# A change to a kernel

A Trainium2 kernel in raw Bass. Each change is traced through the code before it is run; then its result is given, and at the end why.

## The inputs

The reference program's inputs, by name, type and shape:

~~~text
L0_attn_x: float32 [8, 512, 128]
L0_attn_W_qkv: float32 [128, 384]
L0_ffn_gate_weight: float32 [32, 128]
L0_ffn_e_score_correction_bias: float32 [32]
L0_ffn_experts_gate_up: float32 [32, 128, 128]
L0_ffn_experts_down: float32 [32, 128, 64]
L0_ffn_shared_gate_w: float32 [128, 128]
L0_ffn_shared_up_w: float32 [128, 128]
L0_ffn_shared_down_w: float32 [128, 128]
L1_attn_q_w: float32 [128, 128]
L1_attn_q_b: float32 [128]
L1_attn_k_w: float32 [128, 128]
L1_attn_k_b: float32 [128]
L1_attn_v_w: float32 [128, 128]
L1_attn_v_b: float32 [128]
L1_attn_o_w: float32 [128, 128]
L1_attn_o_b: float32 [128]
L1_attn_qn_scale: float32 [128]
L1_attn_kn_scale: float32 [128]
L1_ffn_w_gate: int32 [384, 128]
L1_ffn_w_up: int32 [384, 128]
L1_ffn_w_down: int32 [128, 384]
~~~

## The kernel

This version passes the check below. Parts that the changes do not touch are left out, as marked.

~~~python
import math
from contextlib import ExitStack
import concourse.bass as bass
from concourse import mybir
F32 = mybir.dt.float32
F32R = mybir.dt.float32r
BF16 = mybir.dt.bfloat16
U32 = mybir.dt.uint32
I32 = mybir.dt.int32
ALU = mybir.AluOpType
ACT = mybir.ActivationFunctionType
AX = mybir.AxisListType
# ... lines 13 to 17 left out
HD = P // H
HG = 4
NG = H // HG
CT = P // HG
PARTS = 3
PAIRS = 6
# ... lines 24 to 30 left out
E = 32
# ... lines 32 to 43 left out
FB = 3
LATE = 8
HH = H // 2
# ... lines 47 to 61 left out
TURNS = [t for n in range(S1_N) for t in [g for g, at in GUEST_AT.items() if at == n] + [n]]
BANK = {t: i % FB for i, t in enumerate(TURNS)}
def exists(turn, b):
    if not isinstance(b, int):
        return True
    if isinstance(turn, int):
# ... lines 68 to 74 left out
def turn_before(turn, b):
    order = TURNS[:TURNS.index(turn)]
    for back in range(2):
        for t in reversed(order):
            if BANK[t] == BANK[turn] and exists(t, b - back):
# ... lines 80 to 87 left out
def is_first(b):
    return isinstance(b, int) and b == 0
def is_last(b):
    return isinstance(b, int) and b == NB - 1
def layernorm_buffers(ctx, nc, name):
    def sb(n, shape):
        return ctx.enter_context(nc.sbuf_tensor(f"{name}_{n}", shape, F32))
    def sem(n):
        return ctx.enter_context(nc.semaphore(f"{name}_{n}"))
    return {"st": sb("st", [P, NT, 6]), "mv": sb("mv", [P, NT, 2]), "ve": sb("ve", [P, NT]),
            "rstd": sb("rstd", [P, NT]), "gate": sb("gate", [P, 1]),
            "dve": sem("ln_dve"), "pool": sem("ln_pool"), "centred": sem("ln_centred"), "x_done": sem("x_done")}
def layernorm_stats(nc, dve, ln, b, y):
# ... lines 101 to 103 left out
    nc.vector.memset(ln["gate"][:, :], 0.0)
# ... lines 105 to 130 left out
def write_pairs(sp, scratch, parts, n, done):
    dst = scratch.rearrange("r p t -> p r t")
    for k in range(2):
        src = parts[:, n, 0:2, :] if n == 0 else parts[:, n, 1 + k:2 + k, :].broadcast_to([P, 2, T])
        sp.dma_start(dst[:, 2 * k:2 * k + 2, :], src).then_inc(done, 16)
    sp.dma_start(dst[:, 4:6, :], parts[:, n, 0:3:2, :]).then_inc(done, 16)
def read_pairs(sp, scratch, dst, grp, done):
    for i in range(2):
        src = bass.AP(tensor=scratch.tensor, offset=(i * HH + 2 * grp) * T, ap=[[H * T, QKR], [1, 2 * T]])
        sp.dma_start(dst[HALF * i:HALF * i + QKR, 2 * grp:2 * grp + 2, :], src).then_inc(done, 16)
def split_in_parts(eng, ops, src, rest, parts, k, split, parts_done, zero=None):
    first, last = (0, 2) if k % 2 == 0 else (2, 0)
    def copy(dst, a):
        if zero is None:
            return ops.tensor_copy(dst, a)
        return ops.tensor_tensor(dst, a, zero, ALU.add)
    copy(parts[:, first, :], src).then_inc(split, 1)
    eng.wait_ge(split, 3 * k + 1)
    ops.tensor_tensor(rest, src, parts[:, first, :], ALU.subtract).then_inc(split, 1)
    eng.wait_ge(split, 3 * k + 2)
    copy(parts[:, 1, :], rest).then_inc(split, 1)
    eng.wait_ge(split, 3 * k + 3)
    ops.tensor_tensor(parts[:, last, :], rest, parts[:, 1, :], ALU.subtract).then_inc(parts_done, 1)
# ... lines 154 to 164 left out
def attention0(nc, g, x_t, w_qkv, load_more, more_in):
    X, ident = g["X"], g["ident"]
    scratch = [[nc.dram_tensor(f"parts_{n}{i}", [PAIRS, P, T], BF16).ap() for i in range(2)] for n in "qk"]
    with ExitStack() as ctx:
        def sb(name, shape, dt=F32):
            return ctx.enter_context(nc.sbuf_tensor("a0_" + name, shape, dt))
        def sem(name):
            return ctx.enter_context(nc.semaphore("a0_" + name))
        w = sb("w", [P, 3, P])
        xt = [sb(f"xt{i}", [P, T]) for i in range(2)]
        qk = sb("qk", [P, 2, T])
        rest = sb("rest", [P, 2, T])
        parts = sb("parts", [P, 2, PARTS, T], BF16)
        qs = [sb(f"qs{i}", [P, HH, T], BF16) for i in range(2)]
        ks = [sb(f"ks{i}", [P, HH, T], BF16) for i in range(2)]
        va = [sb(f"va{i}", [P, NT, H, CT]) for i in range(2)]
        prob = sb("prob", [P, PSLOTS, UN, T])
        osb = sb("osb", [P, 2, T])
        nmax = sb("nmax", [P, 2, 2, HH * NT // 2])
        mrest = sb("mrest", [P, 2, HH * NT // 2])
        msplit = sb("msplit", [P, 2, PARTS, HH * NT // 2], BF16)
        mparts = sb("mparts", [HH * NT * PARTS, P], BF16)
        identb = sb("identb", [P, P], BF16)
        rec = sb("rec", [P, NT, HG])
        att = sb("att", [P, NT, P])
        ln = layernorm_buffers(ctx, nc, "a0")
        ps_s = ctx.enter_context(nc.psum_tensor("a0_ps_s", [P, 2, UN, T], F32))
        ps_f = ctx.enter_context(nc.psum_tensor("a0_ps_f", [P, FB, T], F32))
        ps_o = ctx.enter_context(nc.psum_tensor("a0_ps_o", [P, T], F32))
        w_in, x_in, xt_in = sem("w_in"), g["x_in"], [sem(f"xt_in{i}") for i in range(2)]
        cleared = sem("cleared")
        q_done, k_done, v_done = sem("q_done"), sem("k_done"), sem("v_done")
        q_taken, k_taken, v_taken = sem("q_taken"), sem("k_taken"), sem("v_taken")
        split, parts_done = sem("split"), sem("parts_done")
        parts_out, fill_in, max_in = sem("parts_out"), sem("fill_in"), sem("max_in")
        stack_in = [sem(f"stack_in{i}") for i in range(NG)]
        s1_done, max_done = sem("s1_done"), sem("max_done")
        mt_done, mt_chain, mt_parts, mt_copied = (sem(f"mt_{n}") for n in ("done", "chain", "parts", "copied"))
        s2_done, exp_done, pv_done = sem("s2_done"), sem("exp_done"), sem("pv_done")
        o_taken, ot_done, rec_done, att_done, sum_done = (
            sem(n) for n in ("o_taken", "ot_done", "rec_done", "att_done", "sum_done"))
        S2_C, EXP_C, PV_C, O_C, OT_C, ATT_C = NU, 2, PSLOTS // 2, 1, 2, 1
        PARTS_C, OUT_C, MAX_C, MP_C = 2, 6 * 16, 2 * 16, 2
        def turned_max(half_no):
            return ps_f[0:HH * NT * PARTS, BANK[f"max{half_no}"], :].bitcast(BF16)[:, 0:P]
        block = ctx.enter_context(nc.Block())
        @block.sync
        def _(sp):
            def load_xt(b, p):
                sp.dma_start(xt[p][:, :], x_t[:, bass.ds(b * T, T)]).then_inc(xt_in[p], 16)
            def parts_to_dram(b, p):
# ... lines 216 to 221 stand in the diff
                for n, dst in ((0, qs), (1, ks)):
                    read_pairs(sp, scratch[n][p], dst[p], grp, stack_in[grp])
            def max_rows(b, p, half_no):
                sp.wait_ge(mt_copied, 2 * b + half_no + 1)
                for i in range(2):
                    sp.dma_start(qs[p][HALF * i + QKR:HALF * i + MXR, half_no * HH // 2:(half_no + 1) * HH // 2, :],
                                 mparts[i * PARTS * HH * NT // 2:(i + 1) * PARTS * HH * NT // 2, :]).then_inc(max_in, 16)
            def step(b, p, qk_on, front, back):
                if back:
                    max_rows(b, p, 1)
                if front and back:
                    stack(b + 1, 1 - p, NG - 1, True)
                if qk_on:
                    sp.wait_ge(v_done, b + 1)
                    load_xt(b + 2, p)
                    parts_to_dram(b + 2, p)
                if front:
                    max_rows(b + 1, 1 - p, 0)
                if qk_on:
                    sp.wait_ge(parts_out, OUT_C * (b + 3) + OUT_C)
                    for grp in range(NG - 1):
                        stack(b + 2, p, grp, True)
            load_xt(0, 0)
            sp.dma_start(w[:, :, :], w_qkv.rearrange("d (a c) -> d a c", a=3)).then_inc(w_in, 16)
            load_xt(1, 1)
            for i in range(2):
# ... lines 248 to 257 stand in the diff
            sp.wait_ge(parts_out, 2 * OUT_C + OUT_C)
            for grp in range(NG - 1):
                stack(1, 1, grp)
            load_more(sp)
            with sp.Fori(0, (NB - 2) // 2) as i:
                step(2 * i, 0, True, True, True)
                step(2 * i + 1, 1, True, True, True)
            step(NB - 2, 0, False, True, True)
            step(NB - 1, 1, False, False, True)
            more_in(sp)
        @block.scalar
        def _(act):
            def take(dst, src, ready, value, done):
                act.wait_ge(ready, value)
                nc.scalar.activation(dst, src, ACT.Copy).then_inc(done, 1)
            def take_v(b, p):
                take(va[p][:, :, :, 0:HD],
                     ps_f[:, BANK["v"], :].rearrange("p (k h d) -> p k h d", k=NT, h=H), v_done, b + 1, v_taken)
            def take_qk(b, n):
                act.wait_ge(parts_done, 2 * b + n - 1 + PARTS_C)
                take(qk[:, n, :], ps_f[:, BANK["qk"[n]], :], (q_done, k_done)[n], b + 1, (q_taken, k_taken)[n])
            def take_o(b, grp):
                act.wait_ge(ot_done, NG * b + grp - 1 + OT_C)
                take(osb[:, grp % 2, :], ps_o[:, :], pv_done, NE * b + NT * (grp + 1) + PV_C, o_taken)
            def take_max(b, half_no):
                k = 2 * b + half_no
                act.wait_ge(max_in, MAX_C * k + MAX_C)
                take(mparts[:, :], turned_max(half_no), mt_done, k + 1, mt_copied)
            def units(b, p, u0, u1, qk_on, front, back, tail):
                for u in range(u0, u1):
                    if back:
                        act.wait_ge(s2_done, NU * b + u + 1 + S2_C)
                        if u % 2 == 0:
                            act.wait_ge(pv_done, NE * b + u // 2 - PSLOTS // 2 + 1 + PV_C)
                        nc.scalar.activation(prob[:, u % PSLOTS, :, :], ps_s[:, u % 2, :, :], ACT.Exp,
                                             scale=float(P) ** -0.5).then_inc(exp_done, 1)
                    for second in range(2):
                        if second and u % 8 == 1 and (back if u > 8 else tail):
                            take_o(*((b, u // 8 - 1) if u > 8 else (b - 1, NG - 1)))
                        for t in turns_of(u, second):
                            if front and t == "v":
                                take_v(b + 1, 1 - p)
                            if qk_on and t == "q":
                                take_qk(b + 2, 0)
                            if qk_on and t == "k":
                                take_qk(b + 2, 1)
                            if front and t == "max0":
                                take_max(b + 1, 0)
                            if back and t == "max1":
# ... lines 307 to 315 stand in the diff
        def _(pe):
            pe.sem_inc(s2_done, S2_C)
            pe.sem_inc(pv_done, PV_C)
            pe.sem_inc(ot_done, OT_C)
            pe.wait_ge(w_in, 16)
            def turn_max(b, half_no):
                pe.wait_ge(mt_parts, 2 * b + half_no + 1 + MP_C)
                nc.tensor.transpose(turned_max(half_no), msplit[:, :, :, :], identb[:, :]).then_inc(mt_done, 1)
            def v_product(b, p):
                pe.wait_ge(xt_in[p], 8 * (b - p) + 16)
                for kt in range(NT):
                    mm = nc.tensor.matmul(ps_f[:, BANK["v"], kt * P:(kt + 1) * P], xt[p][:, kt * P:(kt + 1) * P],
                                          w[:, 2, :], start=True, stop=True)
                mm.then_inc(v_done, 1)
            def qk_product(b, p, n):
                pe.wait_ge(xt_in[p], 8 * (b - p) + 16)
                nc.tensor.matmul(ps_f[:, BANK["qk"[n]], :], w[:, n, :], xt[p][:, :], start=True,
                                 stop=True).then_inc((q_done, k_done)[n], 1)
            def s1(b, p, n, bank):
                h, qt = s1_place(n)
                if n % (S1_N // NG) == 0:
                    pe.wait_ge(stack_in[h // HG], 64 * (b + 1))
                nc.tensor.matmul(ps_f[:, bank, :], stack_rows(qs[p], h, QKR)[:, qt * P:(qt + 1) * P],
                                 stack_rows(ks[p], h, QKR), start=True, stop=True).then_inc(s1_done, 1)
            def free_bank(b, t):
# ... lines 341 to 344 left out
                if isinstance(t, int):
                    pe.wait_ge(max_done, S1_N * b + t - LATE + 1)
                elif t in "qk":
                    pe.wait_ge(q_taken if t == "q" else k_taken, b + 2)
# ... lines 349 to 354 left out
            def take_turn(b, p, t, qk_on, front, back, tail):
                if isinstance(t, int):
                    if back if t < LATE else front:
                        free_bank(b, t)
                        score_b, n = score_of(t, b - 1)
                        s1(score_b, 1 - p if t < LATE else p, n, BANK[t])
# ... lines 361 to 364 left out
                elif t in "qk":
                    if qk_on:
                        free_bank(b, t)
                        qk_product(b + 1, 1 - p, "qk".index(t))
# ... lines 369 to 383 left out
            def s2(b, p, u):
# ... lines 385 to 388 left out
                for i in range(UN):
                    h = grp * HG + pair * UN + i
                    mm = nc.tensor.matmul(ps_s[:, u % 2, i, :], stack_rows(ks[p], h, MXR)[:, kt * P:(kt + 1) * P],
                                          stack_rows(qs[p], h, MXR), start=True, stop=True)
# ... lines 393 to 396 left out
                    pe.wait_ge(v_taken, b + 1)
                if kt == 0:
                    pe.wait_ge(o_taken, NG * b + grp + O_C)
                pe.wait_ge(exp_done, NU * b + 2 * e + 2 + EXP_C)
                for j in range(HG):
                    mm = nc.tensor.matmul(ps_o[j * CT:(j + 1) * CT, :], va[p][:, kt, grp * HG + j, :],
                                          prob[:, (2 * e + j // UN) % PSLOTS, j % UN, :],
                                          start=(kt == 0), stop=(kt == NT - 1))
                mm.then_inc(pv_done, 1)
            def turn_o(b, grp):
                pe.wait_ge(o_taken, NG * b + grp + 1 + O_C)
                for qt in range(NT):
                    mm = nc.tensor.transpose(ps_f[:, BANK[f"o{grp}"], qt * P:(qt + 1) * P],
                                             osb[:, grp % 2, qt * P:(qt + 1) * P], ident[:, :])
                mm.then_inc(ot_done, 1)
            def units(b, p, u0, u1, qk_on, front, back, tail):
                for u in range(u0, u1):
                    if back:
                        s2(b, p, u)
                    for second in range(2):
                        if second and u % 2 and (back if u > 1 else tail):
                            if u > 1:
                                pv(b, p, u // 2 - 1)
                            else:
# ... lines 421 to 430 stand in the diff
            pe.wait_ge(cleared, 5)
            pe.wait_ge(fill_in, 4 * 16)
            walk(pe, units)
            pv(NB - 1, 1, NE - 1)
            pe.wait_ge(att_done, NG * NB - 1 + ATT_C)
            turn_o(NB - 1, NG - 1)
        @block.vector
        def _(dve):
            dve.sem_inc(max_in, MAX_C)
            dve.sem_inc(att_done, ATT_C)
            dve.wait_ge(g["consts_in"], 16)
            nc.vector.tensor_copy(identb[:, :], ident[:, :]).then_inc(cleared, 1)
            for i in range(2):
                nc.vector.memset(va[i][:, :, :, HD + 1:CT], 0.0).then_inc(cleared, 1)
                nc.vector.memset(va[i][:, :, :, HD:HD + 1], 1.0).then_inc(cleared, 1)
            def reduce_max(b, n, bank):
                h, qt = s1_place(n)
                half_no, col = h // HH, h % HH // 2 * NT + qt
                if n % (S1_N // 2) == 0:
                    dve.wait_ge(mt_parts, 2 * b + half_no - 1 + MP_C)
                dve.wait_ge(s1_done, S1_N * b + n + 1)
                nc.vector.tensor_reduce(nmax[:, half_no, h % 2, col:col + 1], ps_f[:, bank, :], AX.X, ALU.max,
                                        negate=True).then_inc(max_done, 1)
            def divide(b, grp):
                o = ps_f[:, BANK[f"o{grp}"], :].rearrange("p (k j c) -> p k j c", k=NT, c=CT)
                dve.wait_ge(ot_done, NG * b + grp + 1 + OT_C)
                dve.wait_ge(att_done, NG * b + grp + ATT_C)
                nc.vector.reciprocal(rec[:, :, :], o[:, :, :, HD]).then_inc(rec_done, 1)
                dve.wait_ge(rec_done, NG * b + grp + 1)
                dst = att[:, :, grp * HG * HD:(grp + 1) * HG * HD].rearrange("p k (j c) -> p k j c", c=HD)
                nc.vector.tensor_tensor(dst, o[:, :, :, 0:HD],
                                        rec[:, :, :].unsqueeze(3).broadcast_to([P, NT, HG, HD]),
                                        ALU.mult).then_inc(att_done, 1)
            def stats(b):
                dve.wait_ge(sum_done, b + 1)
                layernorm_stats(nc, dve, ln, b, att)
            def units(b, p, u0, u1, qk_on, front, back, tail):
                for u in range(u0, u1):
                    for second in range(2):
                        for t in turns_of(u, second):
                            if back and t in ("o0", "o1", "o2"):
                                divide(b, int(t[1]))
                            if tail and t == "o3":
                                divide(b - 1, NG - 1)
                            if tail and t == STATS_AT:
                                stats(b - 1)
                            if tail and t == NORM_AT:
                                layernorm_apply(nc, dve, g, ln, b - 1, att)
# ... lines 479 to 486 stand in the diff
            layernorm_apply(nc, dve, g, ln, NB - 1, att)
        @block.gpsimd
        def _(pool):
            pool.sem_inc(parts_done, PARTS_C)
            pool.sem_inc(parts_out, OUT_C)
            pool.sem_inc(mt_parts, MP_C)
            def split_max(b, half_no):
                k = 2 * b + half_no
                src = nmax[:, half_no, :, :]
                zero = g["zero"][:, :].unsqueeze(2).broadcast_to(list(mrest.shape))
                pool.wait_ge(mt_done, k)
                pool.wait_ge(max_done, S1_N * b + S1_N // 2 * (half_no + 1))
                nc.gpsimd.tensor_tensor(msplit[:, :, 0, :], src, zero, ALU.add).then_inc(mt_chain, 1)
                pool.wait_ge(mt_chain, 3 * k + 1)
                nc.gpsimd.tensor_tensor(mrest[:, :, :], src, msplit[:, :, 0, :], ALU.subtract).then_inc(mt_chain, 1)
                pool.wait_ge(mt_chain, 3 * k + 2)
                nc.gpsimd.tensor_tensor(msplit[:, :, 1, :], mrest[:, :, :], zero, ALU.add).then_inc(mt_chain, 1)
                pool.wait_ge(mt_chain, 3 * k + 3)
                nc.gpsimd.tensor_tensor(msplit[:, :, 2, :], mrest[:, :, :], msplit[:, :, 1, :],
                                        ALU.subtract).then_inc(mt_parts, 1)
            def add_x(b):
                pool.wait_ge(att_done, NG * (b + 1) + ATT_C)
                nc.gpsimd.tensor_tensor(att[:, :, :], att[:, :, :], X[:, b, :, :], ALU.add).then_inc(sum_done, 1)
            def split_qk(b, n):
                pool.wait_ge(parts_out, OUT_C * b + OUT_C)
                pool.wait_ge((q_taken, k_taken)[n], b + 1)
                split_in_parts(pool, nc.gpsimd, qk[:, n, :], rest[:, n, :], parts[:, n, :, :], 2 * b + n, split,
                               parts_done, g["zero"][:, :].broadcast_to([P, T]))
            def units(b, p, u0, u1, qk_on, front, back, tail):
                if u0 == 0 and back:
                    split_max(b, 1)
                if u0 == 0 and tail:
                    add_x(b - 1)
                    layernorm_pool(nc, pool, g, ln, b - 1)
                if u1 == NU and qk_on:
                    split_qk(b + 2, 0)
                    split_qk(b + 2, 1)
                if u1 == NU and front:
                    split_max(b + 1, 0)
            pool.wait_ge(x_in, 16)
            walk(pool, units)
            add_x(NB - 1)
            layernorm_pool(nc, pool, g, ln, NB - 1)
def attention1_early(ctx, nc, first, wide):
    def sem(name):
        return ctx.enter_context(nc.semaphore("a1_" + name))
    e, place = {}, first
    for name, shape, dt in (("xb", [P, NT, P], F32), ("xr", [P, NT, P], F32), ("ms", [P, NT], F32), ("rr", [P, NT], F32),
                            ("xrh", [P, T], F32R), ("xrl", [P, T], F32R), ("turned", [P, 2, T], F32),
                            ("qk", [P, 2, T], F32), ("rest", [P, T], F32), ("parts", [P, 2, PARTS, T], BF16)):
        e[name] = nc.alloc_sbuf_tensor_at("a1_" + name, shape, dt, offset=place)
        place += -(-math.prod(shape[1:]) * (2 if dt == BF16 else 4) // 32) * 32
# ... lines 539 to 545 left out
    e["scratch"] = [[nc.dram_tensor(f"parts1_{n}{i}", [PAIRS, P, T], BF16).ap() for i in range(2)] for n in "qk"]
    for name in ("w_scaled", "x_step", "x_pow", "xr_done", "xrh_done", "f_done", "f_taken", "rope_done", "split",
                 "parts_done", "parts_out"):
        e[name] = sem(name)
    e["head"] = [sem(f"head_{n}") for n in "qk"]
    e["stack_in"] = [[sem(f"stack_in{i}{j}") for j in range(NG)] for i in range(2)]
    return e
PARTS_C, OUT_C, R_C, FN = 2, 6 * 16, 1, 6
HEAD_RMS, HEAD_POW, HEAD_SCALE, HEAD_TURN, HEAD_Q, HEAD_X = 0, 2, 3, 6, 13, 17
HEAD_W = 12
class Head:
# ... lines 557 to 559 left out
    def tensor(self, pe, k):
        nc, g, e = self.nc, self.g, self.e
        f_done, f_taken, dst = e["f_done"], e["f_taken"], self.ps_t
        if k == HEAD_TURN:
            pe.wait_ge(self.t_taken, self.t_free)
            pe.wait_ge(e["xr_done"], 1)
            for kt in range(NT):
                mm = nc.tensor.transpose(dst[:, kt * P:(kt + 1) * P], e["xr"][:, kt, :], g["ident"][:, :])
            mm.then_inc(f_done, 1)
        if HEAD_Q <= k < HEAD_Q + 4:
# ... lines 570 to 574 left out
            nc.tensor.matmul(dst, e["wh"][:, i, :], e["xrh"][:, :], start=True, stop=False)
            nc.tensor.matmul(dst, e["wl"][:, i, :], e["xrh"][:, :], start=False, stop=False)
            nc.tensor.matmul(dst, e["wh"][:, i, :], e["xrl"][:, :], start=False, stop=True).then_inc(f_done, 1)
        if k == HEAD_X:
            pe.wait_ge(f_taken, 5)
            for kt in range(NT):
                mm = nc.tensor.transpose(dst[:, kt * P:(kt + 1) * P], g["X"][:, 0, kt, :], g["ident"][:, :])
            mm.then_inc(f_done, 1)
    def scalar(self, act, k):
# ... lines 584 to 590 left out
        for n in range(2):
            hi = 2 * n
            if k == HEAD_Q + 3 + 2 * n:
                act.wait_ge(e["rope_done"], n + 1 + R_C)
                nc.scalar.activation(e["parts"][:, n, hi, :], e["qk"][:, n, :], ACT.Copy).then_inc(e["head"][n], 1)
            if k == HEAD_Q + 6 + 2 * n:
                act.wait_ge(e["head"][n], 2)
                nc.scalar.activation(e["parts"][:, n, 1, :], e["rest"][:, :], ACT.Copy).then_inc(e["head"][n], 1)
    def vector_first(self, dve, k):
# ... lines 600 to 604 left out
        if HEAD_Q + 1 <= k < HEAD_Q + 5:
# ... lines 606 to 611 left out
            if i % 2:
                dve.wait_ge(e["f_taken"], i + 2)
                nc.vector.tensor_tensor(e["qk"][:, i // 2, :], turned[:, 0, :], turned[:, 1, :],
                                        ALU.add).then_inc(e["rope_done"], 1)
        for n in range(2):
            hi, lo = 2 * n, 2 - 2 * n
            if k == HEAD_Q + 5 + 2 * n:
                dve.wait_ge(e["head"][n], 1)
                if n:
                    dve.wait_ge(e["parts_done"], 1 + PARTS_C)
                nc.vector.tensor_tensor(e["rest"][:, :], e["qk"][:, n, :], e["parts"][:, n, hi, :],
                                        ALU.subtract).then_inc(e["head"][n], 1)
            if k == HEAD_Q + 7 + 2 * n:
                dve.wait_ge(e["head"][n], 3)
                nc.vector.tensor_tensor(e["parts"][:, n, lo, :], e["rest"][:, :], e["parts"][:, n, 1, :],
                                        ALU.subtract).then_inc(e["parts_done"], 1)
# ... lines 628 to 662 left out
    def sync(self, sp):
        e = self.e
        parts_to_dram(sp, e, 0, 0)
        load_stacks(sp, e, (e["qs0"], e["ks0"]), 0, 0)
def parts_to_dram(sp, e, b, p):
    for n in range(2):
        sp.wait_ge(e["parts_done"], 2 * b + n + 1 + PARTS_C)
        write_pairs(sp, e["scratch"][n][p], e["parts"], n, e["parts_out"])
def load_stacks(sp, e, dsts, b, p):
    sp.wait_ge(e["parts_out"], OUT_C * (b + 1) + OUT_C)
    for grp in range(NG):
        for n, dst in enumerate(dsts):
            read_pairs(sp, e["scratch"][n][p], dst, grp, e["stack_in"][p][grp])
def attention1(nc, g, c, e, xh, xl, ff):
    X, ident = g["X"], g["ident"]
    with ExitStack() as ctx:
        def sb(name, shape, dt=F32):
            return ctx.enter_context(nc.sbuf_tensor("a1_" + name, shape, dt))
        def sem(name):
            return ctx.enter_context(nc.semaphore("a1_" + name))
        w, bqk, norm_scale, vb, ob, cos, sin = (c[n] for n in ATT1_SHAPES)
        xb, xr, ms, rr, xrh, xrl, wh, wl, turned, qk, rest, parts = (
            e[n] for n in ("xb", "xr", "ms", "rr", "xrh", "xrl", "wh", "wl", "turned", "qk", "rest", "parts"))
        xn = xb
        att_t = sb("att_t", [P, T])
        xt = [e["xt0"], sb("xt1", [P, T])]
        qs = [e["qs0"], sb("qs1", [P, HH, T], BF16)]
        ks = [e["ks0"], sb("ks1", [P, HH, T], BF16)]
        va = [sb(f"va{i}", [P, NT, H, CT]) for i in range(2)]
        prob = sb("prob", [P, PSLOTS, UN, T])
        osb = sb("osb", [P, 2, T])
        rec = sb("rec", [P, NT, HG])
        att = sb("att", [P, NT, P])
        ln = layernorm_buffers(ctx, nc, "a1")
        ps_s = ctx.enter_context(nc.psum_tensor("a1_ps_s", [P, 2, UN, T], F32))
        ps_f = ctx.enter_context(nc.psum_tensor("a1_ps_f", [P, 2, T], F32))
        ps_o = ctx.enter_context(nc.psum_tensor("a1_ps_o", [P, T], F32))
        ps_t = ctx.enter_context(nc.psum_tensor("a1_ps_t", [P, NT, P], F32))
        x_step, x_pow, xr_done, xrh_done, f_done, f_taken, rope_done, split, parts_done, parts_out, stack_in = (
            e[n] for n in ("x_step", "x_pow", "xr_done", "xrh_done", "f_done", "f_taken", "rope_done", "split",
                           "parts_done", "parts_out", "stack_in"))
        cleared, v_done, v_taken = sem("cleared"), sem("v_done"), sem("v_taken")
        at_done, at_taken, y_done, y_taken = sem("at_done"), sem("at_taken"), sem("y_done"), sem("y_taken")
        xn_done, x_turned, x_hi, x_parted = sem("xn_done"), sem("x_turned"), sem("x_hi"), sem("x_parted")
        s2_done, exp_done, pv_done = sem("s2_done"), sem("exp_done"), sem("pv_done")
        o_taken, ot_done, rec_done, att_done, sum_done = (
            sem(n) for n in ("o_taken", "ot_done", "rec_done", "att_done", "sum_done"))
# ... lines 710 to 713 left out
        def _(sp):
            def step(b, p, qk_on, front):
                if front:
                    sp.wait_ge(s2_done, NU * b + S2_C)
                    load_stacks(sp, e, (qs[1 - p], ks[1 - p]), b + 1, 1 - p)
                if qk_on:
                    parts_to_dram(sp, e, b + 2, p)
            for src, ints, _, _ in ff["weights"]:
                sp.dma_start(ints[:, :, :], src).then_inc(ff["in"], 16)
            parts_to_dram(sp, e, 1, 1)
# ... lines 724 to 728 left out
        def _(act):
            def take(dst, src, ready, value, done):
                act.wait_ge(ready, value)
                nc.scalar.activation(dst, src, ACT.Copy).then_inc(done, 1)
            def take_o(b, grp):
                act.wait_ge(ot_done, NG * b + grp - 1 + OT_C)
                take(osb[:, grp % 2, :], ps_o[:, :], pv_done, NE * b + NT * (grp + 1) + PV_C, o_taken)
# ... lines 736 to 745 left out
            act.sem_inc(exp_done, EXP_C)
            act.sem_inc(o_taken, O_C)
# ... lines 748 to 750 left out
        def _(pe):
            pe.sem_inc(s2_done, S2_C)
            pe.sem_inc(pv_done, PV_C)
            pe.sem_inc(ot_done, OT_C)
            def v_product(b, p):
                pe.wait_ge(f_taken, FN * (b + 1))
                for kt in range(NT):
                    mm = nc.tensor.matmul(ps_f[:, 1, kt * P:(kt + 1) * P], xt[p][:, kt * P:(kt + 1) * P],
                                          w[:, 4, :], start=True, stop=True)
                mm.then_inc(v_done, 1)
            def front_use(b, p, k, v_too):
# ... lines 762 to 769 left out
                if k < 2:
                    src = (xb, xr)[k]
                    for kt in range(NT):
                        mm = nc.tensor.transpose(ps_f[:, k, kt * P:(kt + 1) * P], src[:, kt, :], g["ident"][:, :])
                else:
                    dst = ps_f[:, k % 2, :]
                    nc.tensor.matmul(dst, wh[:, k - 2, :], xrh[:, :], start=True, stop=False)
                    nc.tensor.matmul(dst, wl[:, k - 2, :], xrh[:, :], start=False, stop=False)
                    mm = nc.tensor.matmul(dst, wh[:, k - 2, :], xrl[:, :], start=False, stop=True)
                mm.then_inc(f_done, 1)
            def s2(b, p, u):
                grp, kt, pair = u // (2 * NT), u // 2 % NT, u % 2
                if u % (2 * NT) == 0:
                    pe.wait_ge(stack_in[p][grp], 32 * (b - p) + 64)
                pe.wait_ge(exp_done, NU * b + u - 1 + EXP_C)
                for i in range(UN):
                    h = grp * HG + pair * UN + i
                    mm = nc.tensor.matmul(ps_s[:, u % 2, i, :], stack_rows(ks[p], h, QKR)[:, kt * P:(kt + 1) * P],
                                          stack_rows(qs[p], h, QKR), start=True, stop=True)
# ... lines 789 to 801 left out
            def turn_o(b, grp):
# ... lines 803 to 809 left out
                for qt in range(NT):
                    mm = nc.tensor.transpose(ps_t[:, qt, :], osb[:, grp % 2, qt * P:(qt + 1) * P], ident[:, :])
# ... lines 812 to 859 left out
        def _(dve):
            dve.sem_inc(y_taken, Y_C)
            dve.sem_inc(x_parted, XP_C)
            dve.sem_inc(att_done, ATT_C)
            def rms(b):
                c = 4 * b
                if not isinstance(b, int):
# ... lines 867 to 878 left out
            def take_front(b, p, k):
                dve.wait_ge(f_done, FN * b + k + 1)
                if k == 0:
                    nc.vector.tensor_copy(xt[p][:, :], ps_f[:, k, :]).then_inc(f_taken, 1)
                    return
                if k == 1:
                    nc.vector.tensor_copy(xrh[:, :], ps_f[:, k, :]).then_inc(xrh_done, 1)
                    dve.wait_ge(xrh_done, b + 1)
                    nc.vector.tensor_tensor(xrl[:, :], ps_f[:, k, :], xrh[:, :], ALU.subtract).then_inc(f_taken, 1)
                    return
                n = (k - 2) // 2
                if k % 2 == 0:
                    dve.wait_ge(parts_done, 2 * b + n - 1 + PARTS_C)
                    dve.wait_ge(rope_done, 2 * b + n + R_C)
                nc.vector.scalar_tensor_tensor(turned[:, k % 2, :], ps_f[:, k % 2, :], bqk[:, k - 2:k - 1],
                                               (cos, sin)[k % 2][:, :], ALU.add, ALU.mult).then_inc(f_taken, 1)
                if k % 2:
                    dve.wait_ge(f_taken, FN * b + k + 1)
                    nc.vector.tensor_tensor(qk[:, n, :], turned[:, 0, :], turned[:, 1, :],
                                            ALU.add).then_inc(rope_done, 1)
            def take_v(b, p):
                if not isinstance(b, int) or b >= 2:
                    dve.wait_ge(pv_done, NE * (b - 1) + PV_C)
                if isinstance(b, int) and b < 2:
                    dve.wait_ge(cleared, 2 * b + 2)
                dve.wait_ge(v_done, b + 1)
                nc.vector.tensor_tensor(va[p][:, :, :, 0:HD],
                                        ps_f[:, 1, :].rearrange("p (k h d) -> p k h d", k=NT, h=H),
                                        vb[:, :].rearrange("p (h d) -> p h d", h=H).unsqueeze(1).broadcast_to(
                                            [P, NT, H, HD]), ALU.add).then_inc(v_taken, 1)
            def divide(b, grp):
# ... lines 910 to 915 left out
                dst = att[:, :, grp * HG * HD:(grp + 1) * HG * HD].rearrange("p k (j c) -> p k j c", c=HD)
                nc.vector.tensor_tensor(dst, o[:, :, :, 0:HD],
# ... lines 918 to 930 left out
            def norm(b):
                layernorm_apply(nc, dve, g, ln, b, att)
                dve.wait_ge(ln["x_done"], b + 1)
                nc.vector.memset(ln["gate"][:, :], 0.0)
                nc.vector.tensor_copy(xn[:, :, :], X[:, b, :, :]).then_inc(xn_done, 1)
            def part_x(b):
                src = ps_t[:, :, :].rearrange("p k d -> p (k d)")
                dve.wait_ge(x_turned, b + 1)
                nc.vector.memset(ln["gate"][:, :], 0.0)
# ... lines 940 to 983 left out
        def _(pool):
# ... lines 985 to 990 left out
            def split_qk(b, n):
                pool.wait_ge(parts_out, OUT_C * b + OUT_C)
                pool.wait_ge(rope_done, 2 * b + n + 1 + R_C)
                split_in_parts(pool, nc.gpsimd, qk[:, n, :], rest[:, :], parts[:, n, :, :], 2 * b + n, split,
                               parts_done, g["zero"][:, :].broadcast_to([P, T]))
# ... lines 996 to 1009 left out
def shared(ctx, nc, x, ident_in, fill):
    def sb(name, shape):
        return ctx.enter_context(nc.sbuf_tensor("g_" + name, shape, F32))
    def sem(name):
        return ctx.enter_context(nc.semaphore(name))
    return {"X": sb("X", [P, NB, NT, P]), "ident": sb("ident", [P, P]), "eps": sb("eps", [P, NT]),
            "neg_half": sb("neg_half", [P, NT]), "zero": sb("zero", [P, 1]), "x": x, "fill": fill, "ident_in": ident_in,
            "x_in": sem("x_in"), "x_out": sem("x_out"), "consts_in": sem("consts_in"), "consts": sem("consts")}
def setup(nc, g):
    with nc.Block() as block:
# ... lines 1020 to 1023 left out
        def _(pool):
            nc.gpsimd.memset(g["eps"][:, :], LN_EPS).then_inc(g["consts"], 1)
            nc.gpsimd.memset(g["neg_half"][:, :], -0.5).then_inc(g["consts"], 1)
            nc.gpsimd.memset(g["zero"][:, :], 0.0).then_inc(g["consts"], 1)
            pool.wait_ge(g["consts"], 3)
def turn_x_and_route(nc, g, r, ctx, xh, xl, weights, gate):
    X, exp_logits = g["X"], g["exp_logits"]
    xt = ctx.enter_context(nc.sbuf_tensor("moe_xt", [P, NB, T], F32))
    ps = ctx.enter_context(nc.psum_tensor("moe_ps_x", [P, 2, T], F32))
    ps_l0 = ctx.enter_context(nc.psum_tensor("moe_ps_l0", [P, T], F32))
    ps_l = ctx.enter_context(nc.psum_tensor("moe_ps_l", [P, 2 * T // E, E], F32))
    turned, copied, x_hi, w_hi, parted, logits, exp_done = (
        ctx.enter_context(nc.semaphore("moe_" + n))
        for n in ("turned", "copied", "x_hi", "w_hi", "parted", "logits", "exp_done"))
    W_POOL, X_POOL = (1, 2), range(5)
    with nc.Block() as block:
        @block.tensor
        def _(pe):
# ... lines 1042 to 1047 left out
            for b in range(NB):
                pe.wait_ge(copied, b + 1)
                for k in range(NT):
                    dst = ps_l0[:, k * E:(k + 1) * E] if b == 0 else ps_l[:, (b - 1) * NT + k, :]
                    mm = nc.tensor.matmul(dst, xt[:, b, k * P:(k + 1) * P], gate[:, :], start=True, stop=True)
# ... lines 1053 to 1055 left out
        def _(act):
            def weight_hi(n):
                nc.scalar.activation(weights[n][1][:, :, :], weights[n][0][:, :, :], ACT.Copy).then_inc(w_hi, 1)
            def x_part(b):
                act.wait_ge(copied, b + 1)
                nc.scalar.activation(xh[:, b, :], xt[:, b, :], ACT.Copy).then_inc(x_hi, 1)
# ... lines 1062 to 1066 left out
            nc.scalar.activation(exp_logits[:, 0:NT, :], ps_l0[:, 0:NT * E].rearrange("p (t e) -> p t e", e=E),
                                 ACT.Exp, scale=-1.0).then_inc(exp_done, 1)
# ... lines 1069 to 1071 left out
            nc.scalar.activation(exp_logits[:, NT:, :], ps_l[:, 0:(NB - 1) * NT, :], ACT.Exp,
                                 scale=-1.0).then_inc(exp_done, 1)
        @block.vector
        def _(dve):
            for b in range(NB):
                dve.wait_ge(turned, b + 1)
                nc.vector.tensor_copy(xt[:, b, :], ps[:, b % 2, :]).then_inc(copied, 1)
# ... lines 1079 to 1087 left out
            for b in range(NB):
                if b not in X_POOL:
                    dve.wait_ge(x_hi, b + 1)
                    nc.vector.tensor_tensor(xl[:, b, :], xt[:, b, :], xh[:, b, :], ALU.subtract).then_inc(parted, 1)
        @block.gpsimd
        def _(pool):
# ... lines 1094 to 1097 left out
            for b in X_POOL:
                pool.wait_ge(x_hi, b + 1)
                nc.gpsimd.tensor_tensor(xl[:, b, :], xt[:, b, :], xh[:, b, :], ALU.subtract).then_inc(parted, 1)
def router_buffers(ctx, nc, g):
    def sb(name, shape, dt=F32):
        return ctx.enter_context(nc.sbuf_tensor("r_" + name, shape, dt))
# ... lines 1104 to 1115 left out
def route_step(nc, eng, ops, g, r, b, k):
# ... lines 1117 to 1129 left out
    if not (isinstance(b, int) and b == 0 and k == 0):
# ... lines 1131 to 1168 left out
def feed_forward(nc, g, name, n_un, xh, xl, wg, wu, wd, routed=None, out=None, after=None):
    with ExitStack() as ctx:
        def sb(n, shape, dt=F32):
            return ctx.enter_context(nc.sbuf_tensor(f"{name}_{n}", shape, dt))
        def sem(n):
            return ctx.enter_context(nc.semaphore(f"{name}_{n}"))
# ... lines 1175 to 1189 left out
        ln = after[0]["ln"] if after else layernorm_buffers(ctx, nc, name)
        ps = ctx.enter_context(nc.psum_tensor(f"{name}_ps", [P, 8, T], F32))
        ps_g, ps_u, ps_d, ps_t = ps[:, 0:RG, :], ps[:, RG:2 * RG, :], ps[:, 6, :], ps[:, 7, :]
        if routed:
# ... lines 1194 to 1197 left out
            c_out, cw_in = sem("c_out"), [sem(f"cw_in{i}") for i in range(RC)]
        g_done, u_done, silu_done, prod_done, hid_done, hh_done, hl_done, d_done, d_taken = (
            sem(n) for n in ("g_done", "u_done", "silu_done", "prod_done", "hid_done", "hh_done",
                             "hl_done", "d_done", "d_taken"))
        t_done, t_taken, ct_turned, ct_taken = (sem(n) for n in ("t_done", "t_taken", "ct_turned", "ct_taken"))
# ... lines 1203 to 1214 left out
        def at(b, j, delay=0):
            back, j = -((j - delay) // n_un), (j - delay) % n_un
            if isinstance(b, int) and not 0 <= b - back < NB:
# ... lines 1218 to 1235 left out
        def head_at(b, j):
            return n_un * (b - NB + 2) + j if head and isinstance(b, int) and b >= NB - 2 else None
        def routes(b):
            return routed and not (isinstance(b, int) and b + 1 >= NB)
        block = ctx.enter_context(nc.Block())
        if routed:
            @block.sync
            def _(sp):
# ... lines 1244 to 1246 left out
                def load_weights(b, j):
# ... lines 1248 to 1251 left out
                    elif not (isinstance(b, int) and b == 0):
# ... lines 1253 to 1277 left out
        def _(pe):
            pe.sem_inc(d_done, C)
            def product(dst, w, x_parts, j):
                hi, lo = x_parts
                nc.tensor.matmul(dst, w[0][:, j, :], hi, start=True, stop=False)
                nc.tensor.matmul(dst, w[1][:, j, :], hi, start=False, stop=False)
                return nc.tensor.matmul(dst, w[0][:, j, :], lo, start=False, stop=True)
# ... lines 1285 to 1302 left out
            def turn(b):
                pe.wait_ge(d_taken, b + 1 + C)
                pe.wait_ge(t_taken, b + C)
                if routed:
                    pe.wait_ge(ct_taken, min(b + 2, NB) if isinstance(b, int) else b + 2)
# ... lines 1308 to 1310 left out
            def turn_ct(b):
                pe.wait_ge(r["vec"], STEPS * (b + 1))
                if not isinstance(b, int) or b >= 2:
# ... lines 1314 to 1332 left out
        def _(act):
            act.sem_inc(silu_done, C)
            act.sem_inc(d_taken, C)
            act.sem_inc(hh_done, C)
# ... lines 1337 to 1362 left out
            def copy_ct(b):
                act.wait_ge(ct_turned, b + 1)
                if not (isinstance(b, int) and b == 0):
# ... lines 1366 to 1370 left out
            if head:
                nc.scalar.activation(head.e["table"][:, :], g["zero"][:, :], ACT.Sigmoid)
        @block.vector
        def _(dve):
            dve.sem_inc(prod_done, C)
            dve.sem_inc(hid_done, C)
            dve.sem_inc(t_taken, C)
            dve.sem_inc(ln["x_done"], 1)
# ... lines 1379 to 1398 left out
            def plain_ready(b, j):
                dve.wait_ge(prod_done, n_un * b + j + 1 + C)
                nc.vector.memset(ln["gate"][:, :], 0.0).then_inc(hid_done, 1)
            def step(b, j):
# ... lines 1403 to 1427 left out
                if head and isinstance(b, int) and b == 0:
# ... lines 1429 to 1431 left out
            if head:
                dve.sem_inc(head.e["rope_done"], R_C)
            walk(dve, step)
        @block.gpsimd
        def _(pool):
            pool.sem_inc(hl_done, C)
# ... lines 1438 to 1455 left out
            if head:
                pool.sem_inc(head.e["parts_done"], PARTS_C)
                pool.sem_inc(head.e["parts_out"], OUT_C)
                pool.sem_inc(head.e["split"], 6)
# ... lines 1460 to 1474 left out
def program(nc, ident, fill, x, x_t, w_qkv, gate_t, bias, wg, wu, wd, w1, b1, v_b, o_b, qn, kn, cos, sin,
            fg, fu, fd, out):
    with ExitStack() as ctx:
# ... lines 1478 to 1485 left out
        with ExitStack() as part:
            def sb(name, shape, dt=F32, ctx=part):
                return ctx.enter_context(nc.sbuf_tensor(name, shape, dt))
# ... lines 1489 to 1491 left out
            def load_moe(sp):
                for dst, src in zip(raw, (wg, wu, wd)):
                    sp.dma_start(dst[:, :, :], src).then_inc(moe_in, 16)
# ... lines 1495 to 1497 left out
            def load_attention1(sp):
                for dst, src in ((c1["w"][:, :, :], w1), (c1["bqk"][:, :], b1), (c1["cos"][:, :], cos),
# ... lines 1500 to 1503 left out
                    sp.dma_start(dst, src).then_inc(c1_in, 16)
# ... lines 1505 to 1521 left out
        with ExitStack() as part:
            def sb(name, shape, dt=F32):
                return part.enter_context(nc.sbuf_tensor(name, shape, dt))
# ... lines 1525 to 1531 left out
def layouts(i):
# ... lines 1533 to 1556 left out
    r["w1"] = np.ascontiguousarray(np.stack([q[:, order], q[:, turned], k[:, order], k[:, turned], v, o], 1))
    qb, kb = np.asarray(i["L1_attn_q_b"]), np.asarray(i["L1_attn_k_b"])
    r["b1"] = np.ascontiguousarray(np.stack([qb[order], qb[turned], kb[order], kb[turned]], 1))
# ... lines 1560 to 1566 left out
    for n, a in (("fg", "gate"), ("fu", "up")):
# ... lines 1568 to 1583 left out
~~~

## The check

Each version is built for the chip and then run in the instruction-level simulator with its race detector on. The run must end, and the outputs must be finite and agree with the reference within bounds. A version can fail by a data race, a semaphore race, a deadlock, NaN or inf, wrong values, a read of memory that it has not written, or a refusal by the build. The simulator fills memory that was never written with NaN and refuses most reads of bytes that still belong to an earlier tile. The race detector takes semaphore waits and drains, with what follows from them, as order. Queue order serves between TensorE's matmuls and transposes, except in the row-tile case below; on another engine it does not order a compute instruction's write after an earlier compute instruction's read, whatever the distance. It also counts as data races, when nothing orders them, two engines on one PSUM bank and 32-partition quadrant, reads included; two matmuls from different row tiles of one tiling mode into one bank and quadrant; and two Pool instructions in which different Q7 cores both read or both write the same 16 partitions, the cores being counted from each operand's start partition. A wait on an engine's compute instruction covers its earlier compute instructions. Most reads of SBUF or PSUM bytes last written under another tensor's name are refused, padding included.

## Change 1, to the kernel above

~~~diff
--- before.py
+++ after.py
@@ -216,6 +216,13 @@
                 for n in range(2):
                     sp.wait_ge(parts_done, 2 * b + n + 1 + PARTS_C)
                     write_pairs(sp, scratch[n][p], parts, n, parts_out)
+            def first_stacks():
+                for n, dst in ((0, qs), (1, ks)):
+                    sp.wait_ge(parts_done, n + 1 + PARTS_C)
+                    write_pairs(sp, scratch[n][0], parts, n, parts_out)
+                sp.wait_ge(parts_out, OUT_C // 2 + OUT_C)
+                for grp in range(NG):
+                    read_pairs(sp, scratch[0][0], qs[0], grp, stack_in[grp])
             def stack(b, p, grp, before=False):
                 if before:
                     sp.wait_ge(s2_done, NU * (b - 2) + (grp + 1) * (NU // NG) + S2_C)
@@ -248,10 +255,7 @@
                 for half in range(2):
                     src = bass.AP(tensor=g["fill"].tensor, offset=0, ap=[[0, PARTS], [1, HH * T]])
                     sp.dma_start(ks[i][HALF * half + QKR:HALF * half + MXR, :, :], src).then_inc(fill_in, 16)
-            parts_to_dram(0, 0)
-            sp.wait_ge(parts_out, OUT_C + OUT_C)
-            for grp in range(NG):
-                stack(0, 0, grp)
+            first_stacks()
             sp.dma_start(X[:, :, :, :], g["x"].rearrange("b (k p) d -> p b k d", p=P)).then_inc(x_in, 16)
             parts_to_dram(1, 1)
             max_rows(0, 0, 0)
@@ -307,9 +311,11 @@
                                 take_max(b, 1)
             act.sem_inc(exp_done, EXP_C)
             act.sem_inc(o_taken, O_C)
+            nc.scalar.activation(osb[:, 0, 0:1], g["zero"][:, :], ACT.Exp)
             act.wait_ge(cleared, 5)
-            take_qk(0, 0)
-            take_qk(0, 1)
+            act.wait_ge(parts_out, OUT_C + OUT_C)
+            for grp in range(NG):
+                read_pairs(act, scratch[1][0], ks[0], grp, stack_in[grp])
             walk(act, units)
             take_o(NB - 1, NG - 1)
         @block.tensor
@@ -421,10 +427,10 @@
                                 pv(b - 1, 1 - p, NE - 1)
                         for t in turns_of(u, second):
                             take_turn(b + 1, 1 - p, t, qk_on, front, back, tail)
-            qk_product(0, 0, 0)
-            if BANK["q"] == BANK["k"]:
-                pe.wait_ge(q_taken, 1)
-            qk_product(0, 0, 1)
+            for n in range(2):
+                pe.wait_ge(xt_in[0], 16)
+                nc.tensor.matmul(ps_f[:, n, :], w[:, n, :], xt[0][:, :], start=True,
+                                 stop=True).then_inc((q_done, k_done)[n], 1)
             pe.wait_ge(q_taken, 1)
             pe.wait_ge(k_taken, 1)
             pe.wait_ge(g["consts_in"], 16)
@@ -479,8 +485,10 @@
                             if isinstance(t, int) and (back if t < LATE else front):
                                 reduce_max(*score_of(t, b), BANK[t])
             for n in range(2):
-                dve.wait_ge((q_taken, k_taken)[n], 1)
-                split_in_parts(dve, nc.vector, qk[:, n, :], rest[:, n, :], parts[:, n, :, :], n, split, parts_done)
+                dve.wait_ge((q_done, k_done)[n], 1)
+                split_in_parts(dve, nc.vector, ps_f[:, n, :], rest[:, n, :], parts[:, n, :, :], n, split, parts_done)
+                dve.wait_ge(parts_done, n + 1 + PARTS_C)
+                nc.vector.memset(ln["gate"][:, :], 0.0).then_inc((q_taken, k_taken)[n], 1)
             walk(dve, units)
             divide(NB - 1, NG - 1)
             stats(NB - 1)
~~~

### Trace

1. Hunks in diff order.
- Sync, new `first_stacks`: writes both `scratch[n][0]` from `parts`, waits on `parts_done` and `parts_out`, and fills only `qs[0]` with `stack_in[grp]`.
- Sync, call site: `parts_to_dram(0, 0)`, the wait `OUT_C + OUT_C` and four `stack(0, 0, grp)` are replaced by `first_stacks()`.
- Scalar: adds an Exp into `osb[:, 0, 0:1]`, drops both `take_qk(0, n)`, waits on `parts_out` and issues four `read_pairs` into `ks[0]`.
- Tensor: the first two products go to `ps_f[:, 0, :]` and `ps_f[:, 1, :]`; the wait between them goes.
- Vector: the split reads `ps_f[:, n, :]`; a `gate` memset raises `q_taken` or `k_taken`.

2. Tensor products. Bank n is 0 or 1, below FB = 3. `pe.wait_ge(xt_in[0], 16)` covers the load of `xt[0]`, and the retained `pe.wait_ge(w_in, 16)` covers `w`. `q_done` and `k_done` each reach 1. With `BANK["q"] == BANK["k"]` the removed wait protected one shared bank; two distinct indices make it unnecessary. PE may write bank 1 while VectorE reads bank 0, which are different banks.

3. Vector split, n = 0. After `q_done >= 1` the copy reads PSUM and writes bf16 `parts[:, 0, 0, :]` in SBUF. The subtraction takes `ps_f` and one SBUF tensor. The Trainium skill's PSUM page allows at most one PSUM tensor input in a VectorE instruction, and this is one. `split` goes 1, 2 with a wait after each, then 3; the final subtraction raises `parts_done` from PARTS_C = 2 to 3. For n = 1 the order of parts is 2, 1, 0, `split` runs 4 to 6 and `parts_done` becomes 4. These counts match `3 * k + ...`.

4. Is the bank free when PE reuses it? `dve.wait_ge(parts_done, n + 1 + PARTS_C)` waits for 3, then 4, and covers the earlier reads of that bank. Only then does the memset raise `q_taken` or `k_taken` to 1, and PE waits for both before `walk`. So reuse is ordered. The two `gate` memsets are separated by waits on `split` and `parts_done` that cover the first.

5. Do later counts of `q_taken` still fit? Previously ACT made the first increment; now VectorE does. ACT's next one, `take_qk(1, 0)`, needs `q_done >= 2`, and PE issues that product after `q_taken >= 1`. The two producers are therefore ordered. Pool's `split_qk(1, 0)` waits for `q_taken >= 2`, so it follows both. The first `qk` write is now block 1's, and nothing reads block 0's `qk` any more.

6. Reuse of `rest`, `parts` and `split` by Pool. `split_qk(1, n)` waits for `parts_out >= 96 + 96 = 192`. That is Pool's own 96 plus all six write DMAs of block 0, which themselves follow VectorE's final parts. No partial count is used there.

7. Scalar additions. The Exp reads `g["zero"]`, memset by Pool in `setup`, and writes one column of `osb`. The first `take_o` into that buffer waits on `pv_done`, whose products wait for `exp_done` from later ACT instructions, so the earlier write is covered. ACT may issue HWDGE copies. Its wait is `parts_out >= 192`, the full total for block 0. Can block 1's writes help meet it? They need `parts_done` from Pool, which waits for 192 itself, so they cannot. `ks[0]` rows from `read_pairs` are disjoint from the filled rows starting at `HALF * half + QKR`.

8. `stack_in[grp]` for block 0: SP adds 2 × 16 for `qs`, ACT 2 × 16 for `ks`, total 64, matching `64 * (b + 1)`. Block 1's `stack` helper adds to the same semaphores only after `parts_out >= 288`. Whether every group of block 0 is consumed before then depends on `s1_place` and the walk, which are left out; nothing is concluded from it.

9. Is there a cycle? PE products need only `w_in` and `xt_in`; VectorE needs `q_done` and `k_done`; SP needs `parts_done`; ACT needs SP's six writes. PE then needs VectorE's taken counts. No edge returns to an earlier stage, so start-up does not deadlock.

10. The SP count in `first_stacks` is next. Each `write_pairs` issues two DMAs in its loop and one after, each adding 16: 48 per n. The loop body has only `sp.wait_ge(parts_done, n + 1 + PARTS_C)` before `write_pairs(...)`. It does not wait for q's DMAs to finish before k's are issued. After the loop, SP executes `sp.wait_ge(parts_out, OUT_C // 2 + OUT_C)`, which is 48 + 96 = 144.

Which increments meet 144? With Pool's initial 96 present, 48 is needed out of 96 now in flight: three q writes and three k writes on one semaphore. Three q writes give 144, but so do two q writes and one k write, or the three k writes alone. Partial engine increments give further mixes.

11. Does queue order select the q writes? Both sets are issued from SP. The Trainium skill's DMA page states that completion is not FIFO per issuing engine, and warns that with two DMAs sharing a semaphore a threshold for the first can be met by the second's increments. The intervening `parts_done >= 4` wait proves that VectorE finished k's split; it says nothing about q's DMAs landing. So no line closes this suspicion.

12. Consequence. After the wait, SP issues `read_pairs(sp, scratch[0][0], qs[0], ...)`, which reads DRAM that q's writes may still be filling. The removed block waited for `OUT_C + OUT_C` = 192, where all six had to land and no mixture was possible. The new partial wait is thus ambiguous, and the DRAM read after it is also unordered with q's writes.

13. Weighing. The wait for 144 with six same-semaphore DMAs outstanding is ambiguous by construction, whatever the timing; the possible data race on `scratch[0][0]` comes from it and is met one instruction later. PSUM use, taken counts and ACT's full wait close. The forecast is failure as a semaphore race at `sp.wait_ge(parts_out, OUT_C // 2 + OUT_C)`, with a data race as the less likely first report.

Verdict before the run: it fails with a semaphore race (chance of passing: 7 in 100).

### Result

The version failed with a semaphore race.

~~~text
SemaphoreRace: SP (I-103) waits for semaphore $147 a0_parts_out >= 144, which can be met by Pool (I-4031) (incremented it to 96), SP (I-95) (incremented it to 112), SP (I-96) (incremented it to 128), SP (I-97) (incremented it to 144) and also by Pool (I-4031) (incremented it to 96), SP (I-99) (incremented it to 160), SP (I-100) (incremented it to 176), SP (I-101) (incremented it to 192): on hardware the wait may pass after either.
~~~

## Trying a fix

Steps 10 and 11 found it: I-103 waits for `a0_parts_out` >= 144. Pool's 96 plus 48 from q's I-95 to I-97 meet it, and so do k's I-99 to I-101. K's increments can be put after that wait: moving it ahead of k's writes does this and keeps the early `qs[0]` reads.

~~~diff
--- before.py
+++ after.py
@@ -220,6 +220,7 @@
                 for n, dst in ((0, qs), (1, ks)):
                     sp.wait_ge(parts_done, n + 1 + PARTS_C)
+                    if n:
+                        sp.wait_ge(parts_out, OUT_C // 2 + OUT_C)
                     write_pairs(sp, scratch[n][0], parts, n, parts_out)
-                sp.wait_ge(parts_out, OUT_C // 2 + OUT_C)
                 for grp in range(NG):
                     read_pairs(sp, scratch[0][0], qs[0], grp, stack_in[grp])
~~~

With k's writes issued after the wait, only Pool's 96 and q's three DMAs can make 144, so the `qs[0]` reads follow q's data. ACT's 192 still needs all six, and q's DMAs depend on nothing of k's, so no cycle appears. The remaining risk is a hidden fault: `stack_in` now has two issuers, and whether block 1's increments stay behind every block 0 wait rests on left-out turn placement. Passing is likely. Chance of passing: 86 in 100.

The patched version passed the check.

The run confirms that the wait for 144 is no longer ambiguous and that the check finds no second fault behind it; the patched version was not run on a chip. The patch cures the fault and keeps the early `qs[0]` reads. It gives up an overlap: k's writes to DRAM now wait until q's have landed. The forecast's `stack_in` risk, which rested on left-out lines, did not show.

## Why change 1 failed

For a wait for at least a count, an increment that it did not count is safe when it is ordered after the wait, or after the increments that the wait counted. K's increments were ordered after neither: by the Trainium skill's DMA page, issue from one engine does not order completion. Before the change, SP waited for block 0's full total and needed every one of its writes.

By that DMA page a chip could be harmed too: the reads may fetch stale q rows. That outcome was not run.

The trace in hindsight. The forecast of failure was right. Step 10 decided it by listing the subsets that reach the threshold, and the message prints the all-k set beside the all-q set. Step 11 supplied the rule that issue from one queue does not settle completion.

The result settles step 13's doubt about which report comes first. Step 12's possible DRAM race on `scratch[0][0]` is absent from the patched version, where the threshold needs all three q writes because k's are issued after the wait. Step 8 met left-out lines and concluded nothing from them; the patched version keeps that `stack_in` layout and passes the check.

To carry over. When a wait asks for only part of what a semaphore may receive, list every increment that may be in flight on that semaphore; if another subset reaches the count, order the other increments after the wait or after the increments that it counts, or give each awaited set its own semaphore.
